# A change to a kernel

A Trainium2 kernel in raw Bass. Each change is traced through the code before it is run; then its result is given, and at the end why.

## The inputs

From the reference program:

~~~python
kernel_name = 'mk_decoder_postln_d1_seqx_r4_31ab53'
~~~

The reference program's inputs, by name, type and shape:

~~~text
x: float32 [4, 512, 512]
ctx_2048: float32 [4, 512, 512]
L0_attn_ln_g: float32 [512]
L0_attn_ln_b: float32 [512]
L0_attn_Wq: float32 [512, 512]
L0_attn_bq: float32 [512]
L0_attn_Wk: float32 [512, 512]
L0_attn_bk: float32 [512]
L0_attn_Wv: float32 [512, 512]
L0_attn_bv: float32 [512]
L0_attn_Wo: float32 [512, 512]
L0_attn_bo: float32 [512]
L0_ffn_router_weight: float32 [512, 64]
L0_ffn_gate_proj: float32 [64, 512, 192]
L0_ffn_up_proj: float32 [64, 512, 192]
L0_ffn_down_proj: float32 [64, 192, 512]
~~~

## The kernel

This version passes the check below. Parts that the changes do not touch are left out, as marked.

~~~python
from contextlib import ExitStack
import concourse.bass as bass
from concourse import mybir
F32 = mybir.dt.float32
F32R = mybir.dt.float32r
BF16 = mybir.dt.bfloat16
I32 = mybir.dt.int32
ALU = mybir.AluOpType
ACT = mybir.ActivationFunctionType
AX = mybir.AxisListType
P = 128
B, S, D = 4, 512, 512
H, DH = 16, 32
NC_ = D // P
NT = S // P
HG = P // DH
E, I, TOPK = 64, 192, 8
CAP = 2 * (2 * 512 * TOPK) // E
TOK = B * S
SLOTS = E * CAP
XROW = D + E
EPS = 1e-5
SCALE = float(DH) ** -0.5
MASKED = -1.0e30
MASKED_BIAS = 10000.0
BIG = 3.0e38
UNITS = B * 2 * NC_
SLOT = 12.0
GAP = 24.0
def split(u):
    return u // (2 * NC_), u // NC_ % 2, u % NC_
def slot_start(u):
    b, a, g = split(u)
    return b * (2 * NC_ * SLOT + GAP) + (a * NC_ + g) * SLOT + a * GAP
def unit(b, a, g):
    return (b * 2 + a) * NC_ + g
def timeline():
    at = []
    def put(pos, kind, n, i=0):
        at.append((pos, len(at), (kind, n, i)))
# ... lines 41 to 108 left out
STEPS = timeline()
KQ = {s: n for n, s in enumerate(s for s in STEPS if s[0] in "kq")}
MISC = {s: n for n, s in enumerate(s for s in STEPS if s[0] in
        ("turn", "denom", "k", "q", "xT", "v", "x2T", "logits", "places", "suffix"))}
MISC_ORDER = list(MISC)
PAIR_USES = [use for s in STEPS for use in
             ([s + (0,), s + (1,)] if s[0] in "ST" else [s + (0,)] if s[0] in ("projA", "back") else [])]
PAIR = {use: n for n, use in enumerate(PAIR_USES)}
PAIRS = 3
Q_BLOCKS = (((3, 0, S),), ((2, 0, S - P), (0, S - P, P)), ((1, 0, 2 * P),))
K_BLOCKS = (((0, 0, S),), ((1, 0, S - P), (3, S - P, P)), ((2, 0, 2 * P),))
MASKED_COLS = ((S - P, S), (S - 2 * P, S), (P, 2 * P))
def kernel_body(nc, x, ctx_in, ln_g, ln_b, Wq, bq, Wk, bk, Wv, bv, Wo, bo, Wr, gate_up, down, out):
    xg = nc.dram_tensor("x2_and_gates", [TOK + CAP, XROW], F32).ap()
    acc = [nc.dram_tensor(f"residual_sum{i}", [TOK + CAP, D], F32).ap() for i in range(2)]
    table = nc.dram_tensor("slot_token", [SLOTS, 1], I32).ap()
    halves = nc.dram_tensor("wv_wo_halves", [2, 2, P, NC_ * D], F32).ap()
    attention_phase(nc, x, ctx_in, ln_g, ln_b, Wq, bq, Wk, bk, Wv, bv, Wo, bo, Wr, xg, acc, table, halves)
    expert_phase(nc, gate_up, down, xg, acc, table)
    final_phase(nc, acc, out)
def attention_phase(nc, x, ctx_in, ln_g, ln_b, Wq, bq, Wk, bk, Wv, bv, Wo, bo, Wr, xg, acc, table, halves):
    with ExitStack() as ctx:
        def sb(name, shape, dt=F32):
            return ctx.enter_context(nc.sbuf_tensor(name, shape, dt))
        def sem(name):
            return ctx.enter_context(nc.semaphore(name))
# ... lines 135 to 137 left out
        vals = sb("vals", [P, NT, D])
        suffix = sb("suffix", [P, NT, D])
        xT_hi = sb("xT_hi", [P, NC_, S], F32R)
        xT_lo = sb("xT_lo", [P, NC_, S], F32R)
        w_hi = {w: sb(f"w_hi_{w}", [P, NC_, D], F32R) for w in ("k", "q", "vo")}
        w_lo = {w: sb(f"w_lo_{w}", [P, NC_, D], F32R) for w in ("k", "q", "vo")}
        part = {(w, p, i): sb(f"part_{w}_{p}{i}", [P, S], F32R) for w in "kq" for p in ("hi", "lo") for i in range(3)}
        p0 = [sb(f"p0_{i}", [P, HG, S]) for i in range(2)]
        p13 = [sb(f"p13_{i}", [P, HG, S]) for i in range(2)]
        p2 = sb("p2", [P, HG, 2 * P])
        probs = ([p0[0], p0[1]], [p13[0], p13[1]], [p2, p2])
        staging = (p0[0], p0[1], p13[0], p13[1])
        max_cols = sb("max_cols", [P, NT, P])
        maxT = [sb(f"maxT{i}", [P, S], F32R) for i in range(2)]
        pick = sb("pick", [P, P], F32R)
        neg_max = [sb(f"neg_max{i}", [P, NT, HG]) for i in range(2)]
        clamped = [sb(f"clamped{i}", [P, NT, HG]) for i in range(2)]
        least = sb("least", [P, NT, HG])
        outT = sb("outT", [P, S])
        denT = sb("denT", [P, S])
        scale_rows = sb("scale_rows", [P, S])
        rden16 = sb("rden16", [P, S // DH])
        den = sb("den", [P, NT, HG])
        rden = [sb(f"rden{i}", [P, NT, HG]) for i in range(2)]
        e_mask = [sb(f"e_mask{i}", [P, NT, HG]) for i in range(2)]
        e_cnt = [sb(f"e_cnt{i}", [P, NT, HG]) for i in range(2)]
        tail = [sb(f"tail{i}", [P, NT, P]) for i in range(2)]
        behind = sb("behind", [P, NT])
        scaled = [sb(f"scaled{i}", [P, S]) for i in range(2)]
        zeros = sb("zeros", [P, 2 * P])
        ident = sb("ident", [P, P])
        ident_bf = sb("ident_bf", [P, P], BF16)
        mask_bf = sb("mask_bf", [P, P], BF16)
        tri = sb("tri", [P, P])
        ones = sb("ones", [P, P])
        tri_before = sb("tri_before", [P, P], BF16)
        ones_bf = sb("ones_bf", [P, P], BF16)
        gcol = sb("gcol", [P, NC_])
        bcol = sb("bcol", [P, NC_])
        bqcol = sb("bqcol", [P, NC_])
        bkcol = sb("bkcol", [P, NC_])
        bv_rows = sb("bv_rows", [P, D])
        bo_rows = sb("bo_rows", [P, D])
        wr_sb = sb("wr_sb", [P, NC_, E])
        minus_bias = sb("minus_bias", [P, 1])
        stats = [sb(f"stats{i}", [P, NT, 6]) for i in range(3)]
        mv = [sb(f"mv{i}", [P, NT, 2]) for i in range(3)]
        var = [sb(f"var{i}", [P, NT]) for i in range(3)]
        rstd = [sb(f"rstd{i}", [P, NT]) for i in range(3)]
        power = sb("power", [P, NT])
        logit = sb("logit", [P, NT, E])
# ... lines 189 to 204 left out
        pair = [ctx.enter_context(nc.psum_tensor(f"pair{i}", [P, 2, 512], F32)) for i in range(PAIRS)]
        o_bank = ctx.enter_context(nc.psum_tensor("o_bank", [P, S], F32))
        misc = ctx.enter_context(nc.psum_tensor("misc", [P, 512], F32))
        cols_loaded = sem("cols_loaded")
        consts_loaded = sem("consts_loaded")
        w_loaded = [sem(f"w_loaded{i}") for i in range(4)]
        w_high = sem("w_high")
        w_low = sem("w_low")
        halves_stored = sem("halves_stored")
        vo_loaded = sem("vo_loaded")
        pool_ready = sem("pool_ready")
        pick_ready = sem("pick_ready")
        x_loaded = sem("x_loaded")
        ctx_loaded = sem("ctx_loaded")
        res_loaded = sem("res_loaded")
        res_ready = sem("res_ready")
        stat_ready = [sem(f"stat_ready{i}") for i in range(3)]
        rstd_step = [sem(f"rstd_step{i}") for i in range(3)]
        rstd_ready = [sem(f"rstd_ready{i}") for i in range(3)]
        normed = [sem(f"normed{i}") for i in range(3)]
        misc_filled = sem("misc_filled")
        max_copied = sem("max_copied")
        den_turned = sem("den_turned")
        den_copied = sem("den_copied")
        part_hi = sem("part_hi")
        part_lo = sem("part_lo")
        xt_hi = sem("xt_hi")
        xt_lo = sem("xt_lo")
        v_ready = sem("v_ready")
        x2t_copied = sem("x2t_copied")
        logit_copied = sem("logit_copied")
        place_read = sem("place_read")
        suffix_copied = sem("suffix_copied")
        s_filled = sem("s_filled")
        s_read = sem("s_read")
        m_ready = sem("m_ready")
        t_filled = sem("t_filled")
        exped = sem("exped")
        masked = sem("masked")
        pv_done = sem("pv_done")
        out_copied = sem("out_copied")
        o_normed = sem("o_normed")
        ot_hi = sem("ot_hi")
        ot_lo = sem("ot_lo")
        proj_filled = sem("proj_filled")
        proj_read = sem("proj_read")
        back_filled = sem("back_filled")
        back_read = sem("back_read")
# ... lines 253 to 257 left out
        logits_ready = sem("logits_ready")
        gexp_ready = sem("gexp_ready")
        chosen_ready = sem("chosen_ready")
        gates_ready = sem("gates_ready")
        routed = sem("routed")
        x2_stored = sem("x2_stored")
        tokens_stored = sem("tokens_stored")
        gates_stored = sem("gates_stored")
        init_stored = sem("init_stored")
        zero_stored = sem("zero_stored")
        INIT_STORES = 16 * (1 + 7 * (CAP // P))
        def seen(n):
            b, a, g = split(n)
            return b * NC_ + g + 1
        def misc_release(step):
            kind, n, i = step
            if kind == "turn":
                return max_copied, n + 1
            if kind == "denom":
                return (den_copied if split(n)[1] else den_turned), seen(n)
            if kind in "kq":
                return part_lo, KQ[step] + 1
            if kind == "logits":
                return logit_copied, n + 1
            if kind == "places":
                return place_read, n + 1
            return {"xT": xt_hi, "v": v_ready, "x2T": x2t_copied, "suffix": suffix_copied}[kind], n * NC_ + i + 1
        def pair_release(use):
            kind, n, i, h = use
            if kind == "S":
                return s_read, n * 6 + i * 2 + h + 1
            if kind == "T":
                return exped, n * 6 + i * 2 + h + 1
            if kind == "projA":
                return proj_read, n * 2 + i + 1
            return back_read, seen(n)
        def wait_misc(eng, step):
            eng.wait_ge(misc_filled, MISC[step] + 1)
        def pair_of(kind, n, i, h=0):
            return pair[PAIR[kind, n, i, h] % PAIRS]
        def heads(h):
            return slice(2 * h, 2 * h + 2)
        def tiles_of(src, b):
            return src[b, :, :].rearrange("(t p) d -> p t d", p=P)
        def by_head(t):
            return t.rearrange("p t (j d) -> p t j d", d=DH)
        def over_head(t):
            return t.unsqueeze(3).to_broadcast([P, NT, HG, DH])
        block = ctx.enter_context(nc.Block())
        @block.sync
        def _(sp):
            def do(kind, n, i):
# ... lines 310 to 316 left out
                elif kind == "residual":
                    if b:
                        sp.wait_ge(x2_stored, b * 32)
                        wait_misc(sp, ("x2T", b - 1, NT - 1))
                    sp.dma_start(x1[:, :, :], tiles_of(x, b)).then_inc(res_loaded, 16)
                    if b == 0:
# ... lines 323 to 327 left out
                elif kind == "store_w":
                    sp.wait_ge(w_low, 3 + n)
                    pieces = (w_hi["vo"], w_lo["vo"]) if n == 0 else (suffix, p13[1])
                    for half, src in enumerate(pieces):
                        flat = src[:, :, :].rearrange("p c n -> p (c n)")
# ... lines 333 to 356 left out
            def load_weights(i):
                w = (Wk, Wq, Wv, Wo)[i]
                sp.dma_start(staging[i][:, :, :], w.rearrange("(c p) n -> p c n", p=P)).then_inc(w_loaded[i], 16)
            def start():
                with nc.allow_non_contiguous_dma(reason="a few vectors laid along partitions"):
                    for vec, col in ((ln_g, gcol), (ln_b, bcol), (bq, bqcol), (bk, bkcol)):
                        sp.dma_start(col[:, :], vec.rearrange("(c p) -> p c", p=P)).then_inc(cols_loaded, 16)
                for n in range(3):
                    load_weights(n)
            def later():
# ... lines 367 to 372 left out
                for h in range(CAP // P):
                    rows = slice(TOK + h * P, TOK + (h + 1) * P)
                    for dst, width in ((xg, XROW), (acc[0], D), (acc[1], D)):
                        for lo in range(0, width, 2 * P):
                            hi = min(width, lo + 2 * P)
                            sp.dma_start(dst[rows, lo:hi], zeros[:, 0:hi - lo]).then_inc(init_stored, 16)
            for step in STEPS:
                do(*step)
# ... lines 381 to 385 left out
        def _(pool):
# ... lines 387 to 414 left out
            def inverse_deviation(i, count):
                pool.wait_ge(stat_ready[i], count)
                pool.tensor_scalar(var[i][:, :], mv[i][:, :, 1], EPS, 0.0, ALU.add, ALU.add).then_inc(rstd_step[i], 1)
                pool.wait_ge(rstd_step[i], count)
                pool.tensor_tensor(rstd[i][:, :], var[i][:, :], power[:, :], ALU.pow).then_inc(rstd_ready[i], 1)
            def do(kind, n, i):
                if kind == "xstat":
                    inverse_deviation(0, n + 1)
                elif kind == "residual":
# ... lines 424 to 426 left out
                    for t in range(NT):
                        add = pool.tensor_tensor(x1[:, t, :], x1[:, t, :], bo_rows[:, :], ALU.add)
                    add.then_inc(res_ready, 1)
                elif kind == "norm1":
                    inverse_deviation(1, n + 1)
# ... lines 432 to 442 left out
                elif kind == "tail":
                    b, a, g = split(n)
                    k = seen(n)
                    pool.wait_ge(e_ready, k)
                    pool.wait_ge(suffix_copied, (b + 1) * NT)
                    if k > 2:
                        pool.wait_ge(resid_done, k - 2)
# ... lines 450 to 453 left out
                elif kind == "divide":
                    b, a, g = split(n)
                    k = seen(n)
                    pool.wait_ge(back_read, k)
# ... lines 458 to 460 left out
                    dst = x1[:, :, g * P:(g + 1) * P]
                    pool.tensor_tensor(dst, dst, tail[k % 2][:, :, :], ALU.add).then_inc(resid_done, 1)
                elif kind == "slot":
                    t, j = i // TOPK, i % TOPK
# ... lines 465 to 474 left out
        def _(pe):
            pe.wait_ge(pool_ready, 3)
            def take_misc(step):
                n = MISC[step]
                if n:
                    pe.wait_ge(*misc_release(MISC_ORDER[n - 1]))
                return misc
            def take_pair(kind, n, i, h=0):
                use = PAIR[kind, n, i, h]
                if use >= PAIRS:
                    pe.wait_ge(*pair_release(PAIR_USES[use - PAIRS]))
                return pair[use % PAIRS]
            def three_passes(dst, pairs, first=True, final=True):
                ops = [(s, m) for s_hi, s_lo, m_hi, m_lo in pairs for s, m in ((s_hi, m_hi), (s_hi, m_lo), (s_lo, m_hi))]
                for i, (s, m) in enumerate(ops):
                    last = nc.tensor.matmul(dst, s, m, start=(first and i == 0), stop=(final and i == len(ops) - 1))
                return last
            def transposed(dst, blocks):
                for i, src in enumerate(blocks):
                    last = nc.tensor.transpose(dst[:, P * i:P * (i + 1)], src, ident[:, :])
                return last
            def project(b, p, chunks):
                bank = pair_of("projA", b, p)
                for t in (2 * p, 2 * p + 1):
                    rows = slice(t * P, (t + 1) * P)
                    last = three_passes(bank[:, t % 2, :], [(xT_hi[:, c, rows], xT_lo[:, c, rows], w_hi["vo"][:, c, :], w_lo["vo"][:, c, :])
                                                            for c in chunks], first=(0 in chunks), final=(NC_ - 1 in chunks))
                return last
            def do(kind, n, i):
                step = (kind, n, i)
                if kind == "xT":
                    bank = take_misc(step)
                    pe.wait_ge(normed[0], n + 1)
                    transposed(bank, [xn[:, t, i * P:(i + 1) * P] for t in range(NT)]).then_inc(misc_filled, 1)
                elif kind in "kq":
                    b, a, g = split(n)
                    bank = take_misc(step)
                    cols = slice(g * P, (g + 1) * P)
                    if a == 0:
                        if n == 0:
                            pe.wait_ge(w_low, 1 if kind == "k" else 2)
                        for c in range(NC_):
                            if g == 0 and kind == "k":
                                pe.wait_ge(xt_lo, b * NC_ + c + 1)
                            last = three_passes(bank[:, :], [(w_hi[kind][:, c, cols], w_lo[kind][:, c, cols], xT_hi[:, c, :], xT_lo[:, c, :])],
                                                first=(c == 0), final=(c == NC_ - 1))
                    else:
                        if kind == "k":
                            pe.wait_ge(ctx_loaded, 16 * (b + 1))
                        else:
                            pe.wait_ge(normed[1], 2 * b + (1 if g == 0 else 2))
                        src = x1 if kind == "q" else ctxv
                        last = transposed(bank, [src[:, t, cols] for t in range(NT)])
                    last.then_inc(misc_filled, 1)
                elif kind == "v":
                    bank = take_misc(step)
                    if i == 0:
                        if n == 0:
                            pe.wait_ge(w_low, 3)
                        else:
                            pe.wait_ge(vo_loaded, 64 * n)
                    rows = slice(i * P, (i + 1) * P)
                    three_passes(bank[:, :], [(xT_hi[:, c, rows], xT_lo[:, c, rows], w_hi["vo"][:, c, :], w_lo["vo"][:, c, :])
                                              for c in range(NC_)]).then_inc(misc_filled, 1)
                elif kind == "S":
                    if i == 0:
                        pe.wait_ge(part_lo, max(KQ["k", n, 0], KQ["q", n, 0]) + 1)
                    both = [take_pair("S", n, i, h) for h in range(2)]
                    banks = [both[j // 2][:, j % 2, :] for j in range(HG)]
                    for qi, at, width in Q_BLOCKS[i]:
                        for q_half, k_half in (("hi", "hi"), ("hi", "lo"), ("lo", "hi")):
                            for j in range(HG):
                                rows = slice(j * DH, (j + 1) * DH)
                                nc.tensor.matmul(banks[j][:, at:at + width], part["q", q_half, n % 3][rows, qi * P:(qi + 1) * P],
                                                 part["k", k_half, n % 3][rows, 0:width],
                                                 start=(at == 0 and q_half == k_half), stop=False,
                                                 skip_group_check=True, tile_position=(j * DH, 0))
                    lo, hi = MASKED_COLS[i]
                    above = mask_bf[:, :] if hi - lo == P else mask_bf[:, :].unsqueeze(1).to_broadcast([P, 2, P])
                    for j in range(HG):
                        dst = banks[j][:, lo:hi]
                        last = nc.tensor.matmul(dst if hi - lo == P else dst.rearrange("p (r n) -> p r n", n=P), ident_bf[:, :], above,
                                                start=False, stop=True, skip_group_check=True)
                        if j % 2 == 1:
# ... lines 559 to 563 left out
                elif kind == "T":
# ... lines 565 to 570 left out
                    for kb, at, width in K_BLOCKS[i]:
                        for p in range(4):
                            for j in range(HG):
                                rows = slice(j * DH, (j + 1) * DH)
                                cols = slice(kb * P, (kb + 1) * P)
                                left_op = pick[rows, :] if p == 3 else part["k", ("hi", "hi", "lo")[p], n % 3][rows, cols]
                                right_op = (maxT[n % 2] if p == 3 else part["q", ("hi", "lo", "hi")[p], n % 3])[rows, S - width:S]
                                last = nc.tensor.matmul(banks[j][:, at:at + width], left_op, right_op, start=(at == 0 and p == 0), stop=(p == 3),
                                                        skip_group_check=True, tile_position=(j * DH, 0))
                                if p == 3 and j % 2 == 1 and kb == K_BLOCKS[i][-1][0]:
                                    last.then_inc(t_filled, 1)
                elif kind == "pv":
                    b, a, g = split(n)
                    if i == 0:
                        if n:
                            pe.wait_ge(out_copied, n)
                        if a == 0:
                            pe.wait_ge(v_ready, (b + 1) * NT)
                        else:
                            pe.wait_ge(ctx_loaded, 16 * (b + 1))
# ... lines 591 to 619 left out
                elif kind == "projB":
                    pe.wait_ge(ot_lo, (n + 1) * NC_)
                    project(n, i, (NC_ - 1,)).then_inc(proj_filled, 1)
                elif kind == "suffix":
                    bank = take_misc(step)
                    pe.wait_ge(ctx_loaded, 16 * (n + 1))
# ... lines 626 to 628 left out
                    last.then_inc(misc_filled, 1)
                elif kind == "x2T":
                    bank = take_misc(step)
                    pe.wait_ge(normed[2], n + 1)
                    transposed(bank, [x1[:, i, c * P:(c + 1) * P] for c in range(NC_)]).then_inc(misc_filled, 1)
                elif kind == "logits":
                    bank = take_misc(step)
                    pe.wait_ge(consts_loaded, 16 * 3)
                    pe.wait_ge(x2t_copied, (n + 1) * NT)
                    for t in range(NT):
                        for c in range(NC_):
                            last = nc.tensor.matmul(bank[:, E * t:E * (t + 1)], suffix[:, t, c * P:(c + 1) * P],
                                                    wr_sb[:, c, :], start=(c == 0), stop=(c == NC_ - 1))
                    last.then_inc(misc_filled, 1)
# ... lines 643 to 646 left out
                        nc.tensor.matmul(bank[:, E * t:E * (t + 1)], ones_bf[:, :], chosen_sum[:, :], start=True, stop=False)
                        for before in range(t):
                            nc.tensor.matmul(bank[:, E * t:E * (t + 1)], ones_bf[:, :], chosen_bf[:, before, :], start=False, stop=False)
                        last = nc.tensor.matmul(bank[:, E * t:E * (t + 1)], tri_before[:, :], chosen_bf[:, t, :],
                                                start=False, stop=True)
                    last.then_inc(misc_filled, 1)
            for step in STEPS:
                do(*step)
        @block.scalar
        def _(act):
            act.wait_ge(pool_ready, 3)
            def do(kind, n, i):
                step = (kind, n, i)
                if kind == "w":
                    dst = suffix[:, :, :].bitcast(F32R) if n == 3 else w_hi[("k", "q", "vo")[n]][:, :, :]
                    act.wait_ge(w_loaded[n], 16)
                    act.activation(dst, staging[n][:, :, :], ACT.Copy).then_inc(w_high, 1)
                elif kind == "xT":
                    if n == 0 and i == 0:
                        act.wait_ge(cols_loaded, 16 * 4)
                    wait_misc(act, step)
                    if n and i == 0:
                        act.wait_ge(proj_filled, 2 * n)
                    if n * NC_ + i >= 2:
                        act.wait_ge(xt_lo, n * NC_ + i - 1)
                    for dst in (scaled[i % 2][:, :], xT_hi[:, i, :]):
                        last = act.activation(dst, misc[:, :], ACT.Identity, bias=bcol[:, i:i + 1], scale=gcol[:, i:i + 1])
                    last.then_inc(xt_hi, 1)
                elif kind in "kq":
                    b, a, g = split(n)
                    wait_misc(act, step)
                    if n >= 3:
                        act.wait_ge(t_filled, 6 * (n - 2))
                    dst = part[kind, "hi", n % 3][:, :]
                    if a == 0:
                        act.activation(dst, misc[:, :], ACT.Identity, bias=(bqcol if kind == "q" else bkcol)[:, g:g + 1]).then_inc(part_hi, 1)
                    else:
                        act.activation(dst, misc[:, :], ACT.Copy).then_inc(part_hi, 1)
                elif kind == "turn":
                    wait_misc(act, step)
                    if n >= 2:
                        act.wait_ge(t_filled, 6 * (n - 1))
                    act.activation(maxT[n % 2][:, :], misc[:, :], ACT.Copy).then_inc(max_copied, 1)
                elif kind == "T":
                    if i == 0 and n >= 2:
                        wait_misc(act, ("denom", n - 2, 0))
                    if i == 2 and n >= 1:
                        wait_misc(act, ("denom", n - 1, 0))
                    if n == 1 and i == 1:
                        act.wait_ge(halves_stored, 64)
                    width = 2 * P if i == 2 else S
                    for h in range(2):
                        act.wait_ge(t_filled, n * 6 + i * 2 + h + 1)
                        act.activation(probs[i][n % 2][:, heads(h), :], pair_of("T", n, i, h)[:, :, 0:width], ACT.Exp,
                                       scale=SCALE).then_inc(exped, 1)
                elif kind == "out":
                    act.wait_ge(pv_done, 3 * n + 3)
                    if n:
                        act.wait_ge(back_filled if split(n - 1)[1] else o_normed, seen(n - 1))
                    act.activation(outT[:, :], o_bank[:, :], ACT.Copy).then_inc(out_copied, 1)
                elif kind == "denom" and split(n)[1]:
                    wait_misc(act, step)
                    if seen(n) > 1:
                        act.wait_ge(back_filled, seen(n) - 1)
                    if split(n)[2] == 0:
                        act.wait_ge(o_normed, seen(n) + NC_ - 1)
                    act.activation(denT[:, :], misc[:, :], ACT.Copy).then_inc(den_copied, 1)
                elif kind == "oT":
                    b, a, g = split(n)
                    act.wait_ge(o_normed, seen(n))
                    wait_misc(act, ("q", unit(b, 0, NC_ - 1), 0))
                    act.activation(xT_hi[:, g, :], xn[:, g, :], ACT.Copy).then_inc(ot_hi, 1)
                elif kind == "tail":
                    k = seen(n)
                    act.wait_ge(m_ready, n + 1)
                    if k > 2:
                        act.wait_ge(tail_ready, k - 2)
                    act.activation(e_mask[k % 2][:, :, :], clamped[k % 2][:, :, :], ACT.Exp, bias=minus_bias[:, 0:1], scale=SCALE).then_inc(e_ready, 1)
                elif kind == "suffix":
                    wait_misc(act, step)
                    if n == 0 and i == 0:
                        act.wait_ge(halves_stored, 64)
                    if n and i == 0:
                        act.wait_ge(tail_ready, n * NC_)
                        wait_misc(act, ("logits", n - 1, 0))
                    act.activation(suffix[:, i, :], misc[:, :], ACT.Copy).then_inc(suffix_copied, 1)
                elif kind == "x2T":
                    wait_misc(act, step)
                    if i == 0:
                        act.wait_ge(tail_ready, (n + 1) * NC_)
                    act.activation(suffix[:, i, :], misc[:, :], ACT.Copy).then_inc(x2t_copied, 1)
                elif kind == "logits":
                    act.wait_ge(logits_ready, n + 1)
                    if n:
                        act.wait_ge(gates_stored, 16 * n)
                    for t in range(NT):
                        last = act.activation(gates[:, t, :], logit[:, t, :], ACT.Exp, bias=neg_top[:, t:t + 1])
                    last.then_inc(gexp_ready, 1)
            for step in STEPS:
                do(*step)
        @block.vector
        def _(dve):
# ... lines 749 to 754 left out
            def aggregate(i):
                dve.drain()
                for t in range(NT):
                    last = dve.bn_aggr(mv[i][:, t, :], stats[i][:, t, :])
                last.then_inc(stat_ready[i], 1)
            def normalize(i, count, src, cols=slice(0, D)):
                dve.wait_ge(rstd_ready[i], count)
                for t in range(NT):
                    last = dve.tensor_scalar(src[:, t, cols], src[:, t, cols], mv[i][:, t, 0:1], rstd[i][:, t:t + 1],
                                             ALU.subtract, ALU.mult)
                last.then_inc(normed[i], 1)
            def do(kind, n, i):
                step = (kind, n, i)
                if kind == "w":
                    dst = staging[3][:, :, :].bitcast(F32R) if n == 3 else w_lo[("k", "q", "vo")[n]][:, :, :]
                    high = suffix if n == 3 else w_hi[("k", "q", "vo")[n]]
                    dve.wait_ge(w_high, n + 1)
                    dve.tensor_tensor(dst, staging[n][:, :, :], high[:, :, :], ALU.subtract).then_inc(w_low, 1)
                elif kind == "xstat":
                    dve.wait_ge(x_loaded, 16 * (n + 1))
                    for t in range(NT):
                        dve.bn_stats(stats[0][:, t, :], xn[:, t, :])
                    aggregate(0)
                elif kind == "xnorm":
                    normalize(0, n + 1, xn)
                elif kind == "xT":
                    dve.wait_ge(xt_hi, n * NC_ + i + 1)
                    dve.tensor_tensor(xT_lo[:, i, :], scaled[i % 2][:, :], xT_hi[:, i, :], ALU.subtract).then_inc(xt_lo, 1)
                elif kind in "kq":
                    b, a, g = split(n)
                    dve.wait_ge(part_hi, KQ[step] + 1)
                    dst, high = part[kind, "lo", n % 3][:, :], part[kind, "hi", n % 3][:, :]
                    if a == 0:
                        dve.scalar_tensor_tensor(out=dst, in0=misc[:, :], scalar=(bqcol if kind == "q" else bkcol)[:, g:g + 1],
                                                 in1=high, op0=ALU.add, op1=ALU.subtract).then_inc(part_lo, 1)
                    else:
                        dve.tensor_tensor(dst, misc[:, :], high, ALU.subtract).then_inc(part_lo, 1)
                elif kind == "v":
                    if n == 0 and i == 0:
                        dve.wait_ge(consts_loaded, 16 * 3)
                    wait_misc(dve, step)
                    if n and i == 0:
                        dve.wait_ge(pv_done, 3 * unit(n - 1, 1, 0))
                    dve.tensor_tensor(vals[:, i, :], misc[:, :], bv_rows[:, :], ALU.add).then_inc(v_ready, 1)
                elif kind == "S":
                    for h in range(2):
                        dve.wait_ge(s_filled, n * 6 + i * 2 + h + 1)
                        for qi, at, width in Q_BLOCKS[i]:
                            last = dve.tensor_reduce(neg_max[n % 2][:, qi, heads(h)], pair_of("S", n, i, h)[:, :, at:at + width], AX.X, ALU.max,
                                                     negate=True)
                        last.then_inc(s_read, 1)
                elif kind == "max":
                    a = split(n)[1]
                    k = seen(n)
                    high, low = max_cols[:, :, 0:P:DH], max_cols[:, :, 1:P:DH]
                    if n:
                        wait_misc(dve, ("turn", n - 1, 0))
                    dve.drain()
                    if a == 0:
                        shift = neg_max[n % 2]
                        dve.tensor_copy(high.bitcast(F32R), shift[:, :, :])
                    else:
                        shift = clamped[k % 2]
                        if k > 2:
                            dve.wait_ge(e_ready, k - 2)
                        dve.tensor_tensor(high.bitcast(F32R), neg_max[n % 2][:, :, :], least[:, :, :], ALU.min)
                        dve.tensor_tensor(shift[:, :, :], neg_max[n % 2][:, :, :], least[:, :, :], ALU.min)
                    dve.drain()
                    dve.tensor_tensor(low, shift[:, :, :], high, ALU.subtract).then_inc(m_ready, 1)
                elif kind == "norm":
                    g = split(n)[2]
                    wait_misc(dve, ("denom", n, 0))
                    dve.transpose(denT[:, :], misc[:, :]).then_inc(den_turned, 1)
                    dve.drain()
                    dve.reciprocal(rden16[:, :], denT[:, 0:S:DH])
# ... lines 830 to 835 left out
                elif kind == "oT":
                    g = split(n)[2]
                    dve.wait_ge(ot_hi, seen(n))
                    dve.tensor_tensor(xT_lo[:, g, :], xn[:, g, :], xT_hi[:, g, :], ALU.subtract).then_inc(ot_lo, 1)
                elif kind == "projB":
                    bank = pair_of("projA", n, i)
# ... lines 842 to 844 left out
                    for t in (2 * i, 2 * i + 1):
                        last = dve.tensor_tensor(x1[:, t, :], bank[:, t % 2, :], x1[:, t, :], ALU.add)
                    last.then_inc(proj_read, 1)
                    dve.drain()
# ... lines 849 to 854 left out
                elif kind == "back":
# ... lines 856 to 864 left out
                    dve.tensor_tensor(tail[k % 2][:, :, :], bank[:, 0, :].rearrange("p (t n) -> p t n", n=P), tail[k % 2][:, :, :],
                                      ALU.add).then_inc(back_read, 1)
                elif kind == "stat2":
                    dve.wait_ge(resid_done, (n + 1) * NC_)
# ... lines 869 to 873 left out
                elif kind == "logits":
                    wait_misc(dve, step)
                    dve.tensor_copy(logit[:, :, :], misc[:, 0:NT * E].rearrange("p (t e) -> p t e", e=E)).then_inc(logit_copied, 1)
                    dve.drain()
                    for t in range(NT):
# ... lines 879 to 897 left out
                elif kind == "places":
# ... lines 899 to 919 left out
                    dve.scalar_tensor_tensor(out=slot8[:, :, :], in0=key8[:, :, :], scalar=-1.0, in1=gone8[:, :, :],
                                             op0=ALU.add, op1=ALU.add).then_inc(routed, 1)
            for step in STEPS:
                do(*step)
RT = CAP // P
MIX = I - P
GU = 2 * I
AHEAD_X = 5
def expert_phase(nc, gate_up, down, xg, acc, table):
    with ExitStack() as ctx:
        def sb(name, shape, dt=F32):
            return ctx.enter_context(nc.sbuf_tensor(name, shape, dt))
        def sem(name):
            return ctx.enter_context(nc.semaphore(name))
# ... lines 934 to 942 left out
        xT_hi = [sb(f"exT_hi{i}", [P, NC_, CAP], F32R) for i in range(2)]
        xT_lo = [sb(f"exT_lo{i}", [P, NC_, CAP], F32R) for i in range(2)]
# ... lines 945 to 950 left out
        ps_x = ctx.enter_context(nc.psum_tensor("ps_x", [P, NC_, CAP], F32))
        ps_gu = [ctx.enter_context(nc.psum_tensor(f"ps_gu{i}", [P, 2, 512], F32)) for i in range(2)]
        ps_y = ctx.enter_context(nc.psum_tensor("ps_y", [P, RT, D], F32))
# ... lines 954 to 976 left out
        def _(sp):
            sp.dma_start(slots[:, :, :], table.rearrange("(p e t) a -> p e (t a)", p=P, t=RT)).then_inc(slots_loaded, 16)
            for e in range(E):
                i = e % 2
                if e >= 2:
                    sp.wait_ge(gu_lo_done, e - 1)
                sp.dma_start(gu[i][:, :, :], gate_up[e, :, :].rearrange("(p c) n -> p c n", c=NC_)).then_inc(gu_loaded[i], 16)
                if e >= 2:
                    sp.wait_ge(dn_lo_done, e - 1)
                sp.dma_start(dn[i][:, 0, :], down[e, 0:P, :]).then_inc(dn_loaded[i], 16)
                sp.dma_start(dn[i][P - MIX:P, 1, :], down[e, P:I, :]).then_inc(dn_loaded[i], 16)
        @block.gpsimd
        def _(pool):
# ... lines 990 to 993 left out
            def gather(e):
                i = e % 4
                if e >= 4:
                    pool.wait_ge(gates_copied, e - 3)
                for t in range(RT):
                    pool.indirect_dma_start(xe[i][:, t, :], None, xg,
                                            bass.IndirectOffsetOnAxis(ap=slots[:, e, t:t + 1], axis=0)).then_inc(gathered[i], 16)
            def scatter(e):
                pool.wait_ge(y_read, e + 1)
                if e >= 2:
                    pool.wait_ge(scattered[e % 2], (e // 2) * (16 * RT))
                for t in range(RT):
                    pool.indirect_dma_start(acc[e % 2], bass.IndirectOffsetOnAxis(ap=slots[:, e, t:t + 1], axis=0),
                                            y[e % 2][:, t, :], None, compute_op=ALU.add).then_inc(scattered[e % 2], 16)
            pool.wait_ge(slots_loaded, 16)
            for e in range(AHEAD_X):
# ... lines 1010 to 1018 left out
            def turn(e):
                pe.wait_ge(gathered[e % 4], (e // 4 + 1) * (16 * RT))
                if e >= 1:
                    pe.wait_ge(x_lo_done, e)
                for t in range(RT):
                    for c in range(NC_):
                        last = nc.tensor.transpose(ps_x[:, c, t * P:(t + 1) * P], xe[e % 4][:, t, c:D:NC_], ident[:, :])
                last.then_inc(x_turned, 1)
            def three_passes(dst, pairs):
                ops = [(s, m) for s_hi, s_lo, m_hi, m_lo in pairs for s, m in ((s_hi, m_hi), (s_hi, m_lo), (s_lo, m_hi))]
                for n, (s, m) in enumerate(ops):
                    last = nc.tensor.matmul(dst, s, m, start=(n == 0), stop=(n == len(ops) - 1))
                return last
            def inner(e):
                i = e % 2
                pe.wait_ge(gu_lo_done, e + 1)
                pe.wait_ge(x_lo_done, e + 1)
                if e >= 2:
                    pe.wait_ge(h_done, e - 1)
                dsts = (ps_gu[i][:, 0, 0:CAP], ps_gu[i][:, 0, CAP:2 * CAP], ps_gu[i][:, 1, 0:CAP])
                for m, dst in enumerate(dsts):
                    cols = slice(m * P, (m + 1) * P)
                    last = three_passes(dst, [(gu_hi[i][:, c, cols], gu_lo[i][:, c, cols], xT_hi[i][:, c, :], xT_lo[i][:, c, :])
                                              for c in range(NC_)])
                last.then_inc(gu_done, 1)
# ... lines 1044 to 1068 left out
        def _(act):
            def high_gu(e):
                i = e % 2
                act.wait_ge(gu_loaded[i], (e // 2 + 1) * 16)
                if e >= 2:
                    act.wait_ge(gu_done, e - 1)
                act.activation(gu_hi[i][:, :, :], gu[i][:, :, :], ACT.Copy).then_inc(gu_hi_done, 1)
            def high_dn(e):
                i = e % 2
                act.wait_ge(dn_loaded[i], (e // 2 + 1) * 32)
                if e >= 2:
                    act.wait_ge(y_filled, e - 1)
                act.activation(dn_hi[i][P - MIX:P, 1, :], dn[i][P - MIX:P, 1, :], ACT.Copy)
                act.activation(dn_hi[i][:, 0, :], dn[i][:, 0, :], ACT.Copy).then_inc(dn_hi_done, 1)
            def high_x(e):
                act.wait_ge(x_turned, e + 1)
                if e >= 2:
                    act.wait_ge(gu_done, e - 1)
                act.activation(xT_hi[e % 2][:, :, :], ps_x[:, :, :], ACT.Copy).then_inc(x_hi_done, 1)
            def gate(e):
                i = e % 2
                act.wait_ge(gu_done, e + 1)
                if e >= 2:
                    act.wait_ge(h_done, e - 1)
                act.activation(silu[i][:, 0, :], ps_gu[i][:, 0, 0:CAP], ACT.Silu)
                act.activation(silu[i][P - MIX:P, 1, :], ps_gu[i][0:MIX, 1, 0:CAP], ACT.Silu).then_inc(silu_done, 1)
            def high_h(e):
                i = e % 2
                act.wait_ge(h_done, e + 1)
                if e >= 2:
                    act.wait_ge(y_filled, e - 1)
                act.activation(h_hi[i][:, :, :], h[i][:, :, :], ACT.Copy).then_inc(h_hi_done, 1)
            def weigh(e):
                act.wait_ge(y_filled, e + 1)
                act.wait_ge(gates_copied, e + 1)
                if e >= 2:
                    act.wait_ge(scattered[e % 2], (e // 2) * (16 * RT))
                for t in range(RT):
                    last = act.activation(y[e % 2][:, t, :], ps_y[:, t, :], ACT.Identity, scale=gate_col[e % 4][:, t, :])
                last.then_inc(y_read, 1)
# ... lines 1109 to 1128 left out
        def _(dve):
            def low_gu(e):
                i = e % 2
                dve.wait_ge(gu_hi_done, e + 1)
                dve.tensor_tensor(gu_lo[i][:, :, :], gu[i][:, :, :], gu_hi[i][:, :, :], ALU.subtract).then_inc(gu_lo_done, 1)
            def low_dn(e):
                i = e % 2
                dve.wait_ge(dn_hi_done, e + 1)
                dve.tensor_tensor(dn_hi[i][0:MIX, 1, :], dn[i][P - MIX:P, 1, :], dn_hi[i][P - MIX:P, 1, :], ALU.subtract)
                dve.tensor_tensor(dn_lo[i][:, :], dn[i][:, 0, :], dn_hi[i][:, 0, :], ALU.subtract).then_inc(dn_lo_done, 1)
            def low_x(e):
                dve.wait_ge(x_hi_done, e + 1)
                dve.tensor_tensor(xT_lo[e % 2][:, :, :], ps_x[:, :, :], xT_hi[e % 2][:, :, :], ALU.subtract).then_inc(x_lo_done, 1)
                if e >= 4:
                    dve.wait_ge(y_read, e - 3)
                dve.tensor_copy(gate_col[e % 4][:, :, :], xe[e % 4][:, :, D + e:D + e + 1]).then_inc(gates_copied, 1)
            def product(e):
                i = e % 2
                dve.wait_ge(silu_done, e + 1)
                if e >= 2:
                    dve.wait_ge(h_hi_done, e - 1)
                dve.tensor_tensor(h[i][:, 0, :], silu[i][:, 0, :], ps_gu[i][:, 0, CAP:2 * CAP], ALU.mult)
                for rows in (slice(0, MIX), slice(P - MIX, P)):
                    last = dve.tensor_tensor(h[i][rows, 1, :], silu[i][P - MIX:P, 1, :], ps_gu[i][P - MIX:P, 1, 0:CAP], ALU.mult)
                last.then_inc(h_done, 1)
            def low_h(e):
                i = e % 2
                dve.wait_ge(h_hi_done, e + 1)
                dve.tensor_tensor(h_lo[i][:, :, :], h[i][:, :, :], h_hi[i][:, :, :], ALU.subtract).then_inc(h_lo_done, 1)
            low_gu(0)
            low_x(0)
# ... lines 1160 to 1174 left out
def final_phase(nc, acc, out):
    with ExitStack() as ctx:
        def sb(name, shape, dt=F32):
            return ctx.enter_context(nc.sbuf_tensor(name, shape, dt))
        def sem(name):
            return ctx.enter_context(nc.semaphore(name))
# ... lines 1181 to 1197 left out
        def _(sp):
            for b in range(B):
                for dst, src in ((r[b], acc[0]), (more[b], acc[1])):
                    sp.dma_start(dst[:, :, :], src[b * S:(b + 1) * S, :].rearrange("(t p) d -> p t d", p=P)).then_inc(loaded[b], 16)
            for b in range(B):
                sp.wait_ge(f_normed, b + 1)
                sp.dma_start(out[b].rearrange("(t p) d -> p t d", p=P), r[b][:, :, :]).then_inc(stored, 16)
            sp.wait_ge(stored, 16 * B)
        @block.gpsimd
        def _(pool):
            pool.memset(power[:, :], -0.5).then_inc(f_const, 1)
            def join(b):
                pool.wait_ge(loaded[b], 32)
                for t in range(NT // 2, NT):
                    pool.tensor_tensor(r[b][:, t, :], r[b][:, t, :], more[b][:, t, :], ALU.add).then_inc(f_joined, 1)
            join(0)
            for b in range(B):
                if b + 1 < B:
                    join(b + 1)
                pool.wait_ge(f_moments, b + 1)
                pool.tensor_scalar(var[:, b, :], mv[:, b, :, 1], EPS, 0.0, ALU.add, ALU.add).then_inc(f_var, 1)
                pool.wait_ge(f_const, 1)
                pool.wait_ge(f_var, b + 1)
# ... lines 1221 to 1245 left out
_INS = ['x', 'ctx_2048', 'L0_attn_ln_g', 'L0_attn_ln_b', 'L0_attn_Wq', 'L0_attn_bq', 'L0_attn_Wk', 'L0_attn_bk',
        'L0_attn_Wv', 'L0_attn_bv', 'L0_attn_Wo', 'L0_attn_bo', 'L0_ffn_router_weight']
def kernel(**inputs):
# ... lines 1249 to 1258 left out
    for name, a in given.items():
        arrays[f"in_{name}"] = a
        args.append(nc.dram_tensor(f"in_{name}", a.shape, _mybir.dt.from_np(a.dtype), kind="ExternalInput").ap())
    args.append(nc.dram_tensor("out_x", (B, S, D), F32, kind="ExternalOutput").ap())
# ... lines 1263 to 1266 left out
~~~

## The check

Each version is built for the chip and then run in the instruction-level simulator with its race detector on. The run must end, and the outputs must be finite and agree with the reference within bounds. A version can fail by a data race, a semaphore race, a deadlock, NaN or inf, wrong values, a read of memory that it has not written, or a refusal by the build. The simulator fills memory that was never written with NaN and refuses most reads of bytes that still belong to an earlier tile.

## Change 1, to the kernel above

~~~diff
--- before.py
+++ after.py
@@ -164,6 +164,7 @@
         tail = [sb(f"tail{i}", [P, NT, P]) for i in range(2)]
         behind = sb("behind", [P, NT])
         scaled = [sb(f"scaled{i}", [P, S]) for i in range(2)]
+        made = [sb(f"made{i}", [P, S]) for i in range(2)]
         zeros = sb("zeros", [P, 2 * P])
         ident = sb("ident", [P, P])
         ident_bf = sb("ident_bf", [P, P], BF16)
@@ -226,8 +227,10 @@
         max_copied = sem("max_copied")
         den_turned = sem("den_turned")
         den_copied = sem("den_copied")
+        part_made = sem("part_made")
         part_hi = sem("part_hi")
         part_lo = sem("part_lo")
+        xt_scaled = sem("xt_scaled")
         xt_hi = sem("xt_hi")
         xt_lo = sem("xt_lo")
         v_ready = sem("v_ready")
@@ -276,12 +279,12 @@
             if kind == "denom":
                 return (den_copied if split(n)[1] else den_turned), seen(n)
             if kind in "kq":
-                return part_lo, KQ[step] + 1
+                return part_made, KQ[step] + 1
             if kind == "logits":
                 return logit_copied, n + 1
             if kind == "places":
                 return place_read, n + 1
-            return {"xT": xt_hi, "v": v_ready, "x2T": x2t_copied, "suffix": suffix_copied}[kind], n * NC_ + i + 1
+            return {"xT": xt_scaled, "v": v_ready, "x2T": x2t_copied, "suffix": suffix_copied}[kind], n * NC_ + i + 1
         def pair_release(use):
             kind, n, i, h = use
             if kind == "S":
@@ -514,7 +517,7 @@
                         if n == 0:
                             pe.wait_ge(w_low, 1 if kind == "k" else 2)
                         for c in range(NC_):
-                            if g == 0 and kind == "k":
+                            if g == 0:
                                 pe.wait_ge(xt_lo, b * NC_ + c + 1)
                             last = three_passes(bank[:, :], [(w_hi[kind][:, c, cols], w_lo[kind][:, c, cols], xT_hi[:, c, :], xT_lo[:, c, :])],
                                                 first=(c == 0), final=(c == NC_ - 1))
@@ -529,6 +532,7 @@
                 elif kind == "v":
                     bank = take_misc(step)
                     if i == 0:
+                        pe.wait_ge(xt_lo, (n + 1) * NC_)
                         if n == 0:
                             pe.wait_ge(w_low, 3)
                         else:
@@ -665,23 +669,29 @@
                     if n == 0 and i == 0:
                         act.wait_ge(cols_loaded, 16 * 4)
                     wait_misc(act, step)
+                    k = n * NC_ + i
+                    if k >= 2:
+                        act.wait_ge(xt_lo, k - 1)
+                    act.activation(scaled[i % 2][:, :], misc[:, :], ACT.Identity, bias=bcol[:, i:i + 1], scale=gcol[:, i:i + 1]).then_inc(xt_scaled, 1)
+                    act.wait_ge(xt_scaled, k + 1)
                     if n and i == 0:
                         act.wait_ge(proj_filled, 2 * n)
-                    if n * NC_ + i >= 2:
-                        act.wait_ge(xt_lo, n * NC_ + i - 1)
-                    for dst in (scaled[i % 2][:, :], xT_hi[:, i, :]):
-                        last = act.activation(dst, misc[:, :], ACT.Identity, bias=bcol[:, i:i + 1], scale=gcol[:, i:i + 1])
-                    last.then_inc(xt_hi, 1)
+                    act.activation(xT_hi[:, i, :], scaled[i % 2][:, :], ACT.Copy).then_inc(xt_hi, 1)
                 elif kind in "kq":
                     b, a, g = split(n)
+                    k = KQ[step]
                     wait_misc(act, step)
+                    if k >= 2:
+                        act.wait_ge(part_lo, k - 1)
+                    if a == 0:
+                        whole = act.activation(made[k % 2][:, :], misc[:, :], ACT.Identity, bias=(bqcol if kind == "q" else bkcol)[:, g:g + 1])
+                    else:
+                        whole = act.activation(made[k % 2][:, :], misc[:, :], ACT.Copy)
+                    whole.then_inc(part_made, 1)
+                    act.wait_ge(part_made, k + 1)
                     if n >= 3:
                         act.wait_ge(t_filled, 6 * (n - 2))
-                    dst = part[kind, "hi", n % 3][:, :]
-                    if a == 0:
-                        act.activation(dst, misc[:, :], ACT.Identity, bias=(bqcol if kind == "q" else bkcol)[:, g:g + 1]).then_inc(part_hi, 1)
-                    else:
-                        act.activation(dst, misc[:, :], ACT.Copy).then_inc(part_hi, 1)
+                    act.activation(part[kind, "hi", n % 3][:, :], made[k % 2][:, :], ACT.Copy).then_inc(part_hi, 1)
                 elif kind == "turn":
                     wait_misc(act, step)
                     if n >= 2:
@@ -781,14 +791,9 @@
                     dve.wait_ge(xt_hi, n * NC_ + i + 1)
                     dve.tensor_tensor(xT_lo[:, i, :], scaled[i % 2][:, :], xT_hi[:, i, :], ALU.subtract).then_inc(xt_lo, 1)
                 elif kind in "kq":
-                    b, a, g = split(n)
-                    dve.wait_ge(part_hi, KQ[step] + 1)
-                    dst, high = part[kind, "lo", n % 3][:, :], part[kind, "hi", n % 3][:, :]
-                    if a == 0:
-                        dve.scalar_tensor_tensor(out=dst, in0=misc[:, :], scalar=(bqcol if kind == "q" else bkcol)[:, g:g + 1],
-                                                 in1=high, op0=ALU.add, op1=ALU.subtract).then_inc(part_lo, 1)
-                    else:
-                        dve.tensor_tensor(dst, misc[:, :], high, ALU.subtract).then_inc(part_lo, 1)
+                    k = KQ[step]
+                    dve.wait_ge(part_hi, k + 1)
+                    dve.tensor_tensor(part[kind, "lo", n % 3][:, :], made[k % 2][:, :], part[kind, "hi", n % 3][:, :], ALU.subtract).then_inc(part_lo, 1)
                 elif kind == "v":
                     if n == 0 and i == 0:
                         dve.wait_ge(consts_loaded, 16 * 3)
~~~

### Trace

1. The hunks in order.
 - A new `made`: two [P, 512] F32 SBUF tensors.
 - New semaphores `part_made` and `xt_scaled`.
 - `misc_release`: kind k/q now gives `part_made` instead of `part_lo`, and kind xT gives `xt_scaled` instead of `xt_hi`.
 - PE k/q with a == 0: the `xt_lo` wait now applies to q at g == 0 as well as k.
 - PE v, i == 0: adds a wait for `xt_lo` (n+1)*4.
 - ACT xT: misc is read once into `scaled`, then `xT_hi` is copied from `scaled`. The `proj_filled` wait moves between the two.
 - ACT k/q: misc goes to `made[k % 2]`, then `made` is copied to the hi part. Adds a `part_lo` k-1 wait.
 - DVE k/q: one subtract, `made` minus hi. It no longer reads misc or the bias columns.

2. Space. `made` adds 4096 bytes per partition. Printed tensors:
 - vals, suffix, xT_hi, xT_lo: 32768.
 - w_hi and w_lo 49152, part 24576: 106496.
 - p0 and p13 32768, p2 4096, max_cols 2048, maxT 4096, pick 512: 150016.
 - neg_max, clamped, least 320; outT, denT, scale_rows 6144; rden16, den, rden, e_mask, e_cnt 512: 156992.
 - tail 4096, behind 16, scaled 4096, zeros 1024: 166224.
 - Seven square constants 2560, four column vectors 64, bv/bo rows 4096, wr_sb 1024, minus_bias 4: 173972.
 - stats, mv, var, rstd, power 496, logit 1024: 175492.
 
 The hidden lines 135 to 137 must hold `xn`, `x1` and `ctxv`, used as [P, NT, D], so 24576 more: 200068. With `made`: 204164. The usable size is about 208 KiB, leaving about 8,700 for lines 189 to 204. Those hold routing tensors such as `gates` (1024), `chosen_bf` (512) and small 8-wide ones. Eight full [P, NT, E] F32 tensors would fit. The exact total cannot be formed, so a modest doubt stays.

3. Is misc free when `part_made` reaches k+1? Readers of misc for a k/q step: formerly ACT and DVE. Now the only reader is `act.activation(made[k % 2]..., misc...)`, which carries `whole.then_inc(part_made, 1)`. An increment on the instruction itself fires on completion. KQ and MISC are both enumerated in STEPS order and ACT runs STEPS in order, so value k+1 belongs to step k. The PE refill is ordered after the only read, and no second engine is on the bank.

4. The same for xT. The single read of misc writes `scaled[i % 2]` and increments `xt_scaled`. With k = n*4 + i, release value n*4+i+1 matches. Its DVE partner reads `scaled` and `xT_hi`, never misc.

5. Can `made` be overwritten too early? Trip k = 0: no wait, slot 0. k = 1: slot 1. k = 2: `act.wait_ge(part_lo, 1)`, and `part_lo` 1 is the DVE subtract that read made[0]. That subtract followed `part_hi` 1, the ACT copy of made[0], so both readers are done. A middle trip k = 17 waits for 16, the end of step 15, same slot. The last trip follows the same formula. `made` has no write other than this one in printed code, and each read follows its write.

6. Same-engine read after write on ACT: `act.wait_ge(part_made, k + 1)` stands between writing `made` and copying it, and `act.wait_ge(xt_scaled, k + 1)` does so for `scaled`. These are needed, since issue order on a queue is not visibility. Both semaphores have only ACT increments, in order, so no wait can be met by a foreign increment.

7. `scaled` reuse: k = 2 waits `xt_lo` 1; k = 4 (n = 1, i = 0) waits 3, i.e. step k = 2 of the same slot finished. Its write now precedes the `proj_filled` wait. Does anything else printed read `scaled`? `projB` and `project` read `xT_hi`/`xT_lo`. So moving the `scaled` write ahead of the `proj_filled` wait exposes nothing printed. The copy to `xT_hi` still sits after `proj_filled` 2n, and the DVE write of `xT_lo` follows `xt_hi`.

8. The PE used to learn through misc that `xT_hi` was written. Which PE reads leaned on that? k with g == 0 waits `xt_lo` b*4+c+1 per chunk. q with g == 0 now waits too, whichever of k and q comes first. Later g steps follow their own g == 0 step on the PE queue. v at i == 0 waits (n+1)*4: for n = 0, value 4; for n = 3, value 16, and 16 is the total of xT steps. `project` follows `ot_lo` in the printed projB; the projA lines are left out and unaltered.

9. PE reads of parts: S at i == 0 waits `part_lo` for the later of k and q of unit n. DVE increments in order, so both lo parts are ready, and hi before them. T of unit n waits on `maxT`, made from the maxima of S, so T follows S.

10. Overwriting parts: the copy into `part[kind, "hi", n % 3]` still comes after `t_filled` 6*(n-2). For n = 3 that is 6, all six groups of unit 0. For n = 31 it is 174, through unit 28. The lo write follows `part_hi`, hence also the wait. DVE reads of the old hi part ended before S of that unit.

11. Could the new waits close a cycle? In the old code the next misc step after kq k-1 waited on `part_lo` k, so ACT reaching kq k had already implied `part_lo` ≥ k. The new wait asks only for k-1, which is weaker. The PE releases are earlier than before. The `xt_lo` waits in q and v refer to xT steps whose results those very matmuls consume, so they precede them. ACT waiting on its own increment waits for an instruction already issued. No cycle.

12. What else was carried by `part_lo` through misc? Staging reuse is the candidate: T of unit 0 with i == 1 writes `p13[0]`, which is `staging[2]`, read by DVE for w 2. Ordering comes from `t_filled`, from S, which waits `part_lo` of unit 0, and from v waiting `w_low` 3 if it stands before T. The positions are in the left-out `timeline`. Only DVE work placed between unit 0's q and a later misc k/q could lose cover. p0[0] and p0[1] are covered by PE waits `w_low` 1 and 2, and p13[1] by `halves_stored`. No printed line shows a gap.

13. Removed DVE waits: only `part_hi`, kept in new form. The DVE read of `bqcol`/`bkcol` vanishes, and ACT reads them after `cols_loaded` 64. Legality: ACT reads PSUM and SBUF, and DVE has two SBUF tensors both starting at partition 0. Shapes are [P, 512] throughout. F32R outputs are still written by ACT copies and DVE subtracts.

14. Values: `made` holds fp32 misc + bias, hi its F32R rounding, lo the difference. That is the split of before, with the sum formed once.

15. Weighing: the riskiest new access is the ACT write of `made[k % 2]` against the DVE subtract two steps back, closed by `act.wait_ge(part_lo, k - 1)`. Next is the PE read of `xT_lo` in v, closed by the added `xt_lo` wait. What remains are the unprinted SBUF bytes and an ordering through the hidden `timeline`. The forecast is a pass.

Verdict before the run: it passes the check (chance of passing: 86 in 100).

### Result

The version passed the check.

## Why change 1 passed

A near version failed with a data race:

~~~text
RaceCondition: Single-core race (core 0)
READ(xT_lo) without proper synchronization with prior op WRITE(xT_lo) which is DVE instruction #155, but this READ is only synchronized with DVE instructions through #154.
Prior Instruction I-10339 : DVE TensorTensor wait:S[xt_hi]>=8 out=[dt.float32r@xT_lo_set+1536:[[2048, 128], [1, 512]]] in=[dt.float32@scaled1_set:[[512, 128], [1, 512]], dt.float32r@xT_hi_set+1536:[[2048, 128], [1, 512]]] op=AluOpType.subtract  update:S[xt_lo]++1
[cut]
~~~

From that version to this one:

~~~diff
--- before.py
+++ after.py
@@ -518,5 +518,5 @@
                             pe.wait_ge(w_low, 1 if kind == "k" else 2)
                         for c in range(NC_):
-                            if g == 0 and kind == "k":
+                            if g == 0:
                                 pe.wait_ge(xt_lo, b * NC_ + c + 1)
                             last = three_passes(bank[:, :], [(w_hi[kind][:, c, cols], w_lo[kind][:, c, cols], xT_hi[:, c, :], xT_lo[:, c, :])],
@@ -533,4 +533,5 @@
                     bank = take_misc(step)
                     if i == 0:
+                        pe.wait_ge(xt_lo, (n + 1) * NC_)
                         if n == 0:
                             pe.wait_ge(w_low, 3)
~~~

The easiest break is the PE reading `xT_lo` before DVE has written it. The misc release of an xT step never covered that step's own `xT_lo` write: the old one was `xt_hi`, the new one is `xt_scaled`, both ACT increments that come before it. In the kernel above, a k/q step on misc released through `part_lo`. DVE increments that and runs in order, so such a step between xT and a reader also covered the earlier `xT_lo` writes. `part_made` comes from ACT and carries only the DVE work that ACT had already waited for.

The near version raced on exactly this buffer. The unordered write waits `xt_hi` >= 8 at offset 1536, so it is batch 1, chunk 3 (1*4+3+1). The cut message names the write, not the reader. The differing lines leave q at g == 0 or v as the likely reader. That a k/q step stood between them in the passing kernel is also likely; `timeline` is not printed.

The rule, from the code and the message, is that the PE needs a wait that a DVE increment at or after the write meets, itself or through an engine that had waited for it. `if g == 0:` now gives q `xt_lo` up to 8 in batch 1, and `pe.wait_ge(xt_lo, (n + 1) * NC_)` gives v the same 8. `xT_hi` is covered too, since each `xt_lo` increment follows `xt_hi`. So k, q and v each now have a PE wait for their own data, whichever of them comes first; the projA lines are not printed.

The trace in hindsight. The forecast was right. Step 8 decided it: it lists k, q and v as readers and gives the `xt_lo` counts that close them. Step 8 looks only at "that `xT_hi` was written"; the cover of `xT_lo` through the `part_lo` release, which the near run points to, is not named. Step 12 asks what else `part_lo` carried but tests only staging.

Steps 2 and 12 rested on left-out lines, step 8 for projA. The pass settles that the SBUF total builds with `made` and that the checker finds no staging race. It proves nothing about the chip.

To carry over. When a bank release moves from the last engine's semaphore to an earlier engine's, list every buffer the later engine wrote before that increment and check that each reader on the waiting engine stands behind another wait that covers it, its own or an earlier one on that engine.
